# Splitting the last row tile's attention product into two column halves, and starting the first chunk's edge-weight pipeline one step earlier

A Trainium2 kernel in raw Bass, reviewed for correctness before it was run.

## The reference

~~~python
import numpy as np
import jax
import jax.numpy as jnp
def _softmax(x, axis=-1):
    return jax.nn.softmax(x, axis=axis)
def _gelu(x):
    return jax.nn.gelu(x, approximate=True)
def _silu(x):
    return jax.nn.silu(x)
def _sigmoid(x):
    return jax.nn.sigmoid(x)
def _layernorm(x, axis=-1, eps=1e-05):
    m = jnp.mean(x, axis=axis, keepdims=True)
    v = jnp.var(x, axis=axis, keepdims=True)
    return (x - m) / jnp.sqrt(v + eps)
def _scatter_add(tgt, idx, src, axis=0):
    return tgt.at[idx].add(src)
def _segment_sum(src, seg, n):
    return jax.ops.segment_sum(src, seg, n)
kernel_name = 'mk_adj_preln_d1_adj_r2_ff9b28'
def setup_inputs(seed: int=0):
    np.random.seed(seed)
    _w = jnp.asarray
    def _rec_inputs():
        import jax
        import jax.numpy as jnp
        _gk = jax.random.key(seed)
        x = -0.0005963 + 1.001 * jax.random.normal(jax.random.fold_in(_gk, 1), (2048, 256), jnp.float32)
        _w = (1.0 + jnp.arange(2048, dtype=jnp.float32)) ** (-0.5)
        _w = _w / _w.mean()
        _pij = jnp.clip(0.0078125 * _w[:, None] * _w[None, :], 0.0, 1.0)
        _a = jax.random.uniform(jax.random.fold_in(_gk, 2), (2048, 2048)) < _pij
        _af = _a.astype(jnp.float32)
        adj = _af
        return (x, adj)
    x, adj = _rec_inputs()
    def _L0_gnn_setup():
        import jax, jax.numpy as jnp
        import numpy as np
        N = 3072
        D_IN = 256
        D_OUT = 256
        DENSITY = 0.005
        key = jax.random.key(seed)
        ks = jax.random.split(key, 12)
        x = jax.random.normal(ks[0], (N, D_IN), dtype=jnp.float32)
        adj_a = (jax.random.uniform(ks[1], (N, N)) < DENSITY).astype(jnp.float32)
        adj_b = (jax.random.uniform(ks[2], (N, N)) < DENSITY).astype(jnp.float32)
        W_sa = jax.random.normal(ks[3], (D_IN, D_OUT), dtype=jnp.float32) * (1.414 / np.sqrt(D_IN + D_OUT))
        a_sa = jax.random.normal(ks[4], (1, 2 * D_OUT), dtype=jnp.float32) * (1.414 / np.sqrt(1 + 2 * D_OUT))
        stdv = 1.0 / np.sqrt(D_OUT)
        W_gcnb = jax.random.uniform(ks[5], (D_IN, D_OUT), minval=-stdv, maxval=stdv, dtype=jnp.float32)
        b_gcnb = jax.random.uniform(ks[6], (D_OUT,), minval=-stdv, maxval=stdv, dtype=jnp.float32)
        s = 1.0 / np.sqrt(2 * D_IN)
        Wa = jax.random.uniform(ks[7], (1, 2 * D_IN), minval=-s, maxval=s, dtype=jnp.float32)
        ba = jax.random.uniform(ks[8], (1,), minval=-s, maxval=s, dtype=jnp.float32)
        Wb = jax.random.uniform(ks[9], (1, 2 * D_IN), minval=-s, maxval=s, dtype=jnp.float32)
        bb = jax.random.uniform(ks[10], (1,), minval=-s, maxval=s, dtype=jnp.float32)
        return {'x': x, 'adj_a': adj_a, 'adj_b': adj_b, 'W_sa': W_sa, 'a_sa': a_sa, 'W_gcnb': W_gcnb, 'b_gcnb': b_gcnb, 'Wa': Wa, 'ba': ba, 'Wb': Wb, 'bb': bb}
    _L0_gnn_all = _L0_gnn_setup()
    _L0_gnn_in = {k: v for k, v in _L0_gnn_all.items() if k in ('W_sa', 'a_sa', 'W_gcnb', 'b_gcnb', 'Wa', 'ba', 'Wb', 'bb')}
    del _L0_gnn_all
    return {'x': x, 'adj': adj, 'L0_gnn_W_sa': _L0_gnn_in['W_sa'], 'L0_gnn_a_sa': _L0_gnn_in['a_sa'], 'L0_gnn_W_gcnb': _L0_gnn_in['W_gcnb'], 'L0_gnn_b_gcnb': _L0_gnn_in['b_gcnb'], 'L0_gnn_Wa': _L0_gnn_in['Wa'], 'L0_gnn_ba': _L0_gnn_in['ba'], 'L0_gnn_Wb': _L0_gnn_in['Wb'], 'L0_gnn_bb': _L0_gnn_in['bb']}
def reference(x, adj, L0_gnn_W_sa, L0_gnn_a_sa, L0_gnn_W_gcnb, L0_gnn_b_gcnb, L0_gnn_Wa, L0_gnn_ba, L0_gnn_Wb, L0_gnn_bb):
    import jax
    import jax.numpy as jnp
    def _L0_gnn_ref(x, adj_a, adj_b, W_sa, a_sa, W_gcnb, b_gcnb, Wa, ba, Wb, bb):
        import jax, jax.numpy as jnp
        import numpy as np
        N = 3072
        D_IN = 256
        D_OUT = 256
        DENSITY = 0.005
        type_sum_a = adj_a @ x
        type_sum_b = adj_b @ x
        attn_a = jax.nn.sigmoid(jnp.concatenate([type_sum_a, x], axis=1) @ Wa.T + ba)
        attn_b = jax.nn.sigmoid(jnp.concatenate([type_sum_b, x], axis=1) @ Wb.T + bb)
        h = x @ W_sa
        Hd = h.shape[1]
        s_left = h @ a_sa[0, :Hd]
        s_right = h @ a_sa[0, Hd:]
        scores = s_left[:, None] + s_right[None, :]
        e = jnp.where(adj_a != 0, jnp.exp(-jax.nn.leaky_relu(scores, 0.01)), 0.0)
        attn = e / (jnp.sum(e, axis=1, keepdims=True) + 1e-05)
        x_a = attn @ h
        x_b = adj_b @ (x @ W_gcnb) + b_gcnb
        return jax.nn.sigmoid(attn_a * x_a + attn_b * x_b)
    h = jnp.maximum(_layernorm(x, axis=-1), 0.0)
    x = x + _L0_gnn_ref(h, adj, adj, L0_gnn_W_sa, L0_gnn_a_sa, L0_gnn_W_gcnb, L0_gnn_b_gcnb, L0_gnn_Wa, L0_gnn_ba, L0_gnn_Wb, L0_gnn_bb)
    return x
_drawn_inputs = setup_inputs
def setup_inputs(seed=0):
    import zlib
    import numpy as np
    out = dict(_drawn_inputs(seed))
    spreads = {}
    factors = {'L0_gnn_W_sa': 2.942, 'L0_gnn_a_sa': 8.0, 'L0_gnn_b_gcnb': 23.426, 'L0_gnn_Wa': 4.262}
    for name, (base, spread) in spreads.items():
        noise = np.random.default_rng([zlib.crc32(name.encode()), seed]).standard_normal(out[name].shape)
        drawn = base * np.exp(spread * noise) if base else spread * noise
        out[name] = jnp.asarray(drawn.astype(out[name].dtype))
    for name, factor in factors.items():
        out[name] = (out[name] * factor).astype(out[name].dtype)
    return out
~~~

## The kernel before

This version passed the check below.

~~~python
from contextlib import ExitStack
import math
import concourse.bass as bass
from concourse import mybir
F32 = mybir.dt.float32
F16 = mybir.dt.float16
I32 = mybir.dt.int32
ALU = mybir.AluOpType
ACT = mybir.ActivationFunctionType
P = 128
N = 2048
D = 256
NT = N // P
KT = D // P
GT = 4
NG = NT // GT
CW = 256
NCH = N // CW
TPC = CW // P
NP = NT // 2
HALF = NP // 2
RING = 4
LAG = 2
BANK = 512
WB = 3
H0_SCALE = 2.0 ** 11
W_SCALE = 2.0 ** 5
PROD = H0_SCALE * W_SCALE
MV_SCALE = 2.0 ** 4
E_SCALE = 2.0 ** 15
FAR = 60000.0
LN_EPS = 1e-5
SUM_EPS = 1e-5
SLOPE = 0.01
MAGIC = float(0x5f3759df)
SL, SR, UA, UB, CA, CB = range(6)
NX = 6
C_AVEC, C_GATE, C_BAB, C_BIAS = 0, 4, 12, 14
C_WT = C_BIAS + D
C_END = C_WT + KT * D
def build(nc, x, adj_t, weights, consts, out):
    with ExitStack() as ctx:
        def sb(name, shape, dt):
            return ctx.enter_context(nc.sbuf_tensor(name, shape, dt))
        def sem(name):
            return ctx.enter_context(nc.semaphore(name))
        ps = ctx.enter_context(nc.psum_tensor("ps", [P, 8, BANK], F32))
        w_sb = sb("w_sb", [P, KT, 2, D], F32)
        c_sb = sb("c_sb", [P, C_END], F32)
        w_hi = sb("w_hi", [P, KT, 2, D], F16)
        w_lo = sb("w_lo", [P, KT, 2, D], F16)
        wx = sb("wx", [P, KT, NX], F32)
        wx_hi = sb("wx_hi", [P, KT, NX], F16)
        wx_lo = sb("wx_lo", [P, KT, NX], F16)
        ident = sb("ident", [P, P], F32)
        log_e = sb("log_e", [P, 1], F32)
        x_sb = sb("x_sb", [P, NT, D], F32)
        stats = sb("stats", [P, NT, 6], F32)
        mean_var = sb("mean_var", [P, NT, 2], F32)
        var_s = sb("var_s", [P, NT], F32)
        half_bits = sb("half_bits", [P, NT], F32)
        guess = sb("guess", [P, NT], F32)
        shift = sb("shift", [P, NT], F32)
        ratio = sb("ratio", [P, NT], F32)
        newton = sb("newton", [P, NT], F32)
        corr = sb("corr", [P, NT], F32)
        xn = sb("xn", [P, 2, GT, D], F32)
        h0t_hi = sb("h0t_hi", [P, KT, N], F16)
        h0t_lo = sb("h0t_lo", [P, KT, N], F16)
        mv_hi = sb("mv_hi", [P, NT, 2, D + 2], F16)
        mv_lo = sb("mv_lo", [P, NT, 2, D + 2], F16)
        exs = sb("exs", [P, NT, NX], F32)
        factor_r = sb("factor_r", [P, NT], F32)
        factor_l = sb("factor_l", [P, NT], F32)
        scale_a = sb("scale_a", [P, NT], F32)
        scale_b = sb("scale_b", [P, NT], F32)
        columns = sb("columns", [P, NT, 3], F32)
        eps_col = sb("eps_col", [P, NT], F32)
        gate_c = sb("gate_c", [P, NT, 2], F32)
        sl_row = sb("sl_row", [P, N], F32)
        adj16 = sb("adj16", [P, 2, NT, CW], F16)
        far = sb("far", [P, 2, 2 * HALF, CW], F16)
        e_raw = sb("e_raw", [P, RING, 2, CW], F32)
        e_hi = sb("e_hi", [P, NT, CW], F16)
        e_lo = sb("e_lo", [P, NT, CW], F16)
        gate_in = sb("gate_in", [P, 2, TPC, 2], F32)
        gate_t = sb("gate_t", [P, 2, TPC, 2], F32)
        gate_b = sb("gate_b", [P, 2, TPC], F32)
        den = sb("den", [P, 2, TPC], F32)
        rden = sb("rden", [P, 2, TPC], F32)
        weight_a = sb("weight_a", [P, 2, TPC], F32)
        part_b = sb("part_b", [P, TPC, D], F32)
        gated_b = sb("gated_b", [P, 2, TPC, D], F32)
        logit = sb("logit", [P, TPC, D], F32)
        res = sb("res", [P, 2, TPC, D], F32)
        w_landed = sem("w_landed")
        c_landed = sem("c_landed")
        x_landed = [sem(f"x_landed{g}") for g in range(NG)]
        adj_landed = [[sem(f"adj_landed{s}{h}") for h in range(2)] for s in range(2)]
        ident_ready = sem("ident_ready")
        consts_ready = sem("consts_ready")
        wl_product = sem("wl_product")
        wx_scaled = sem("wx_scaled")
        wx_high = sem("wx_high")
        wx_ready = sem("wx_ready")
        w_high = sem("w_high")
        w_ready = sem("w_ready")
        stats_done = sem("stats_done")
        moments_done = sem("moments_done")
        var_scaled = sem("var_scaled")
        bits_halved = sem("bits_halved")
        guess_ready = sem("guess_ready")
        shift_ready = sem("shift_ready")
        newton_step = sem("newton_step")
        corr_ready = sem("corr_ready")
        normed = sem("normed")
        last_normed = sem("last_normed")
        xh_ready = sem("xh_ready")
        turned = sem("turned")
        h0t_high = sem("h0t_high")
        h0t_ready = sem("h0t_ready")
        narrow_product = sem("narrow_product")
        exs_ready = sem("exs_ready")
        factors_done = sem("factors_done")
        scales_ready = sem("scales_ready")
        columns_scaled = sem("columns_scaled")
        columns_high = sem("columns_high")
        narrow_ready = sem("narrow_ready")
        sl_turned = sem("sl_turned")
        sl_ready = sem("sl_ready")
        wide_product = sem("wide_product")
        wide_high = sem("wide_high")
        wide_ready = sem("wide_ready")
        far_ready = sem("far_ready")
        z_done = sem("z_done")
        exp_done = sem("exp_done")
        e_high = sem("e_high")
        e_ready = sem("e_ready")
        pair_used = sem("pair_used")
        b_done = sem("b_done")
        last_tile_done = sem("last_tile_done")
        gate_arg = sem("gate_arg")
        b_read = sem("b_read")
        gate_tanh = sem("gate_tanh")
        gate_b_done = sem("gate_b_done")
        b_gated = sem("b_gated")
        den_done = sem("den_done")
        rden_done = sem("rden_done")
        weight_done = sem("weight_done")
        a_read = sem("a_read")
        tanh_done = sem("tanh_done")
        res_ready = sem("res_ready")
        res_free = [sem(f"res_free{s}") for s in range(2)]
        wt_sb = c_sb[:, C_WT:C_END].rearrange("p (k d) -> p k d", k=KT)
        def t_bank(g, k):
            return ps[:, 2 * (g % 2) + k, :]
        def wide_bank(t):
            return ps[:, 4 + t % WB, :].rearrange("p (m d) -> p m d", m=2)
        narrow_bank = ps[:, 7, 0:8 * NT].rearrange("p (t n) -> p t n", n=8)
        wl_bank = ps[:, 7, 8 * NT:8 * NT + 2 * KT].rearrange("p (k n) -> p k n", k=KT)
        def a_bank(s, q):
            return ps[:, 4 * s + q, 0:D + 1]
        def b_bank(s, q):
            return ps[:, 4 * s + TPC + q, 0:D + 2]
        block = ctx.enter_context(nc.Block())
        @block.sync
        def _(sp):
            for g in range(NG):
                sp.dma_start(x_sb[:, g * GT:(g + 1) * GT, :], x[:, g * GT:(g + 1) * GT, :]).then_inc(x_landed[g], 16)
            with sp.Fori(0, NCH // 2 - 1) as r:
                for s in range(2):
                    c = r * 2 + s
                    sp.wait_ge(res_ready, c + 1)
                    sp.dma_start(out[:, bass.ds(c * TPC, TPC), :], res[:, s, :, :]).then_inc(res_free[s], 16)
            sp.wait_ge(res_ready, NCH - 1)
            sp.dma_start(out[:, NT - 2 * TPC:NT - TPC, :], res[:, 0, :, :]).then_inc(res_free[0], 16)
            for q in range(TPC):
                sp.wait_ge(res_ready, NCH + q)
                sp.dma_start(out[:, NT - TPC + q, :], res[:, 1, q, :]).then_inc(res_free[1], 16)
            for s in range(2):
                sp.wait_ge(res_free[s], 16 + 16 * (NCH // 2 + s * (TPC - 1)))
        @block.gpsimd
        def _(pool):
            def load_adj(s, c):
                for half in range(2):
                    js = slice(half * NT // 2, (half + 1) * NT // 2)
                    pool.dma_start(adj16[:, s, js, :], adj_t[bass.ds(c, 1), :, js, :])\
                        .then_inc(adj_landed[s][half], 16)
            def correct(g):
                ts = slice(g * GT, (g + 1) * GT)
                u, n, y = ratio[:, ts], newton[:, ts], corr[:, ts]
                step = g * 11
                pool.wait_ge(guess_ready, g + 1)
                pool.tensor_tensor(n, guess[:, ts], guess[:, ts], ALU.mult).then_inc(newton_step, 1)
                pool.wait_ge(newton_step, step + 1)
                pool.tensor_tensor(u, n, var_s[:, ts], ALU.mult).then_inc(newton_step, 1)
                pool.wait_ge(newton_step, step + 2)
                pool.tensor_scalar(y, u, -0.5, 1.5, ALU.mult, ALU.add).then_inc(newton_step, 1)
                for i in range(2):
                    step = g * 11 + 3 + 4 * i
                    pool.wait_ge(newton_step, step)
                    pool.tensor_tensor(n, y, y, ALU.mult).then_inc(newton_step, 1)
                    pool.wait_ge(newton_step, step + 1)
                    pool.tensor_tensor(n, n, u, ALU.mult).then_inc(newton_step, 1)
                    pool.wait_ge(newton_step, step + 2)
                    pool.tensor_scalar(n, n, -0.5, 1.5, ALU.mult, ALU.add).then_inc(newton_step, 1)
                    pool.wait_ge(newton_step, step + 3)
                    pool.tensor_tensor(y, y, n, ALU.mult).then_inc(newton_step, 1)
                pool.wait_ge(newton_step, g * 11 + 11)
                pool.tensor_scalar(scale_b[:, ts], y, MV_SCALE / PROD, None, ALU.mult).then_inc(corr_ready, 1)
            pool.memset(ident[:, :], 0.0).then_inc(ident_ready, 1)
            pool.wait_ge(ident_ready, 1)
            pool.affine_select(out=ident[:, :], in_=ident[:, :], compare_op=ALU.not_equal, fill=1.0,
                               base=0, pattern=[[-1, P]], channel_multiplier=1).then_inc(ident_ready, 1)
            pool.wait_ge(c_landed, 16)
            pool.tensor_scalar(wx[:, :, UA:UA + 4], c_sb[:, C_GATE:C_GATE + 4 * KT].rearrange("p (k n) -> p k n", k=KT),
                               W_SCALE, None, ALU.mult).then_inc(wx_scaled, 1)
            pool.wait_ge(wx_scaled, 2)
            pool.tensor_copy(wx_hi[:, :, :], wx[:, :, :]).then_inc(wx_high, 1)
            pool.wait_ge(wx_high, 1)
            pool.tensor_tensor(wx_lo[:, :, :], wx[:, :, :], wx_hi[:, :, :], ALU.subtract).then_inc(wx_ready, 1)
            correct(0)
            correct(1)
            pool.wait_ge(x_landed[NG - 1], 16)
            load_adj(0, 0)
            correct(2)
            load_adj(1, 1)
            correct(3)
            pool.wait_ge(factors_done, NG)
            pool.tensor_scalar(columns[:, :, 0], factor_r[:, :], MV_SCALE, None, ALU.mult)
            pool.tensor_scalar(columns[:, :, 1:3], exs[:, :, UA:UA + 2], MV_SCALE, None, ALU.mult).then_inc(columns_scaled, 1)
            pool.tensor_scalar(eps_col[:, :], factor_l[:, :], SUM_EPS * E_SCALE * MV_SCALE, None, ALU.mult)
            for m in range(2):
                pool.tensor_scalar(gate_c[:, :, m], exs[:, :, CA + m], c_sb[:, C_BAB + m:C_BAB + m + 1], None, ALU.add)
            pool.wait_ge(columns_scaled, 1)
            pool.tensor_copy(mv_hi[:, :, 0, D], columns[:, :, 0])
            pool.tensor_copy(mv_hi[:, :, 1, D:D + 2], columns[:, :, 1:3]).then_inc(columns_high, 1)
            pool.wait_ge(columns_high, 1)
            pool.tensor_tensor(mv_lo[:, :, 0, D], columns[:, :, 0], mv_hi[:, :, 0, D], ALU.subtract)
            pool.tensor_tensor(mv_lo[:, :, 1, D:D + 2], columns[:, :, 1:3], mv_hi[:, :, 1, D:D + 2], ALU.subtract)\
                .then_inc(narrow_ready, 1)
            for g in range(NG):
                if g < NG - 1:
                    pool.wait_ge(normed, (g + 1) * GT)
                else:
                    pool.wait_ge(last_normed, GT)
                xs = x_sb[:, g * GT:(g + 1) * GT, :]
                pool.tensor_scalar(xs, xs, 0.5, None, ALU.add).then_inc(xh_ready, 1)
            with pool.Fori(0, NCH // 2 - 1) as r:
                for s in range(2):
                    c = r * 2 + s
                    pool.wait_ge(b_done, (c + 1) * TPC)
                    pool.wait_ge(far_ready, (c + 1) * 2)
                    load_adj(s, c + 2)
        def dve_far(dve, c, s, half, landed):
            dve.wait_ge(adj_landed[s][half], landed)
            if not isinstance(c, int) or c >= 1:
                dve.wait_ge(z_done, c * NP - NP + (half + 1) * HALF)
            js = slice(half * 2 * HALF, (half + 1) * 2 * HALF)
            dve.tensor_scalar(far[:, half, :, :], adj16[:, s, js, :], -FAR, FAR, ALU.mult, ALU.add)\
                .then_inc(far_ready, 1)
        def dve_z(dve, c, p):
            if not isinstance(c, int) or c * NP + p >= RING:
                dve.wait_ge(e_ready, c * NP + p - RING + 1)
            for u in range(2):
                j = 2 * p + u
                ins = dve.scalar_tensor_tensor(out=e_raw[:, p % RING, u, :], in0=sl_row[:, bass.ds(c * CW, CW)],
                                               scalar=exs[:, j, SR:SR + 1], in1=far[:, p // HALF, j % (2 * HALF), :],
                                               op0=ALU.add, op1=ALU.max)
            ins.then_inc(z_done, 1)
        def act_exp(act, p, n):
            act.wait_ge(z_done, n + 1)
            act.activation(e_raw[:, p % RING, :, :], e_raw[:, p % RING, :, :], ACT.Exp,
                           bias=log_e[:, 0:1], scale=SLOPE - 1.0).then_inc(exp_done, 1)
        def act_high(act, p, n):
            if not isinstance(n, int) or n >= NP:
                act.wait_ge(pair_used, n - NP + 1)
            act.wait_ge(exp_done, n + 1)
            act.activation(e_hi[:, 2 * p:2 * p + 2, :], e_raw[:, p % RING, :, :], ACT.Copy).then_inc(e_high, 1)
        def dve_low(dve, p, n):
            dve.wait_ge(e_high, n + 1)
            dve.tensor_tensor(e_lo[:, 2 * p:2 * p + 2, :], e_raw[:, p % RING, :, :],
                              e_hi[:, 2 * p:2 * p + 2, :], ALU.subtract).then_inc(e_ready, 1)
        def dve_part_b(dve, c, s):
            dve.wait_ge(b_done, c * TPC + TPC)
            bank = ps[:, 4 * s + TPC:4 * s + 2 * TPC, :]
            dve.scalar_tensor_tensor(out=gate_in[:, s, :, :], in0=bank[:, :, D:D + 2], scalar=1.0 / MV_SCALE,
                                     in1=gate_c[:, bass.ds(c * TPC, TPC), :], op0=ALU.mult, op1=ALU.add).then_inc(gate_arg, 1)
            if not isinstance(c, int) or c >= 1:
                dve.wait_ge(b_gated, c * TPC)
            bias = c_sb[:, C_BIAS:C_BIAS + D].rearrange("p (o d) -> p o d", o=1).broadcast_to([P, TPC, D])
            dve.scalar_tensor_tensor(out=part_b[:, :, :], in0=bank[:, :, 0:D], scalar=1.0 / MV_SCALE,
                                     in1=bias, op0=ALU.mult, op1=ALU.add).then_inc(b_read, 1)
        def act_gates(act, c, s):
            act.wait_ge(gate_arg, c + 1)
            act.activation(gate_t[:, s, :, :], gate_in[:, s, :, :], ACT.Tanh, scale=0.5).then_inc(gate_tanh, 1)
        def dve_gate_b(dve, c, s):
            dve.wait_ge(gate_tanh, c + 1)
            dve.tensor_scalar(gate_b[:, s, :], gate_t[:, s, :, 1], 1.0, None, ALU.add).then_inc(gate_b_done, 1)
        def act_gated_b(act, c, s):
            act.wait_ge(b_read, c + 2)
            act.wait_ge(gate_b_done, c + 1)
            for q in range(TPC):
                act.activation(gated_b[:, s, q, :], part_b[:, q, :], ACT.Copy, scale=gate_b[:, s, q:q + 1]).then_inc(b_gated, 1)
        def dve_den(dve, c, s, q, nq, n):
            if nq == TPC:
                dve.wait_ge(pair_used, (c + 1) * NP)
            else:
                dve.wait_ge(last_tile_done, q + 1)
            dve.tensor_tensor(den[:, s, q:q + nq], ps[:, 4 * s + q:4 * s + q + nq, D], eps_col[:, bass.ds(c * TPC + q, nq)],
                              ALU.add).then_inc(den_done, 1)
        def dve_rden(dve, s, q, nq, n):
            dve.wait_ge(den_done, n + 1)
            dve.reciprocal(rden[:, s, q:q + nq], den[:, s, q:q + nq]).then_inc(rden_done, 1)
        def dve_weight_a(dve, c, s, q, nq, n):
            dve.wait_ge(rden_done, n + 1)
            dve.wait_ge(gate_tanh, c + 1)
            dve.scalar_tensor_tensor(out=weight_a[:, s, q:q + nq], in0=gate_t[:, s, q:q + nq, 0], scalar=1.0,
                                     in1=rden[:, s, q:q + nq], op0=ALU.add, op1=ALU.mult).then_inc(weight_done, 1)
        def dve_logit(dve, c, s, q, nq, n):
            dve.wait_ge(weight_done, n + 1)
            for qq in range(q, q + nq):
                dve.wait_ge(b_gated, c * TPC + qq + 1)
                ins = dve.scalar_tensor_tensor(out=logit[:, qq, :], in0=a_bank(s, qq)[:, 0:D], scalar=weight_a[:, s, qq:qq + 1],
                                               in1=gated_b[:, s, qq, :], op0=ALU.mult, op1=ALU.add)
            ins.then_inc(a_read, 1)
        def act_tanh(act, q, nq, n):
            act.wait_ge(a_read, n + 2)
            act.activation(logit[:, q:q + nq, :], logit[:, q:q + nq, :], ACT.Tanh, scale=0.25).then_inc(tanh_done, 1)
        def dve_result(dve, c, s, q, nq, n, stores):
            dve.wait_ge(tanh_done, n + 1)
            dve.wait_ge(res_free[s], 16 * stores + 16)
            dve.scalar_tensor_tensor(out=res[:, s, q:q + nq, :], in0=logit[:, q:q + nq, :], scalar=0.5,
                                     in1=x_sb[:, bass.ds(c * TPC + q, nq), :], op0=ALU.mult, op1=ALU.add).then_inc(res_ready, 1)
        @block.scalar
        def _(act):
            act.dma_start(c_sb[:, :], consts).then_inc(c_landed, 16)
            act.dma_start(w_sb[:, :, :, :], weights).then_inc(w_landed, 16)
            def norm(g):
                act.wait_ge(shift_ready, g + 1)
                if g >= 2:
                    act.wait_ge(turned, g - 1)
                for t in range(g * GT, (g + 1) * GT):
                    act.activation(xn[:, g % 2, t % GT, :], x_sb[:, t, :], ACT.Identity, bias=shift[:, t:t + 1],
                                   scale=guess[:, t:t + 1]).then_inc(normed, 1)
            def relu_high(g):
                act.wait_ge(turned, g + 1)
                for k in range(KT):
                    act.activation(h0t_hi[:, k, g * GT * P:(g + 1) * GT * P], t_bank(g, k), ACT.Relu).then_inc(h0t_high, 1)
            def factors(g):
                ts = slice(g * GT, (g + 1) * GT)
                act.wait_ge(exs_ready, g + 1)
                act.activation(factor_r[:, ts], exs[:, ts, SR], ACT.Exp, scale=-SLOPE)
                act.activation(factor_l[:, ts], exs[:, ts, SL], ACT.Exp, scale=SLOPE).then_inc(factors_done, 1)
            def wide_highs(g, half):
                act.wait_ge(scales_ready, g + 1)
                for t in range(g * GT + 2 * half, g * GT + 2 * half + 2):
                    act.wait_ge(wide_product, t + 1)
                    act.activation(mv_hi[:, t, 0, 0:D], wide_bank(t)[:, 0, :], ACT.Copy, scale=scale_a[:, t:t + 1])
                    act.activation(mv_hi[:, t, 1, 0:D], wide_bank(t)[:, 1, :], ACT.Copy, scale=scale_b[:, t:t + 1])\
                        .then_inc(wide_high, 1)
            def sl_rows(first, last, bank):
                cols = slice(first * CW, (last + 1) * CW)
                act.wait_ge(sl_turned, last + 1)
                act.activation(sl_row[:, cols], bank, ACT.Copy).then_inc(sl_ready, 1)
            def chunk0_w(p):
                act_exp(act, p, p)
                if p:
                    act_high(act, p - 1, p - 1)
            norm(0)
            act.wait_ge(wl_product, 1)
            act.activation(wx[:, :, 0:2], wl_bank, ACT.Copy, scale=W_SCALE).then_inc(wx_scaled, 1)
            act.wait_ge(w_landed, 16)
            for k in range(KT):
                act.activation(w_hi[:, k, :, :], w_sb[:, k, :, :], ACT.Copy, scale=W_SCALE).then_inc(w_high, 1)
            relu_high(0)
            norm(1)
            relu_high(1)
            factors(0)
            norm(2)
            act.wait_ge(consts_ready, 1)
            wide_highs(0, 0)
            factors(1)
            wide_highs(0, 1)
            relu_high(2)
            wide_highs(1, 0)
            factors(2)
            sl_rows(0, 0, ps[:, 0, 0:CW])
            wide_highs(1, 1)
            relu_high(3)
            wide_highs(2, 0)
            chunk0_w(0)
            factors(3)
            wide_highs(2, 1)
            chunk0_w(1)
            wide_highs(3, 0)
            chunk0_w(2)
            sl_rows(1, 1, ps[:, 0, CW:2 * CW])
            for b in range(1, NCH // 2):
                sl_rows(2 * b, 2 * b + 1, ps[:, b, :])
            wide_highs(3, 1)
            for p in range(3, NP):
                chunk0_w(p)
            def step(c, s, whole):
                for p in range(NP):
                    n = c * NP + p
                    act_exp(act, p, n)
                    act_high(act, (p - 1) % NP, n - 1)
                    if p == 1:
                        act_gates(act, c - 1, 1 - s)
                    if p == 4:
                        act_gated_b(act, c - 1, 1 - s)
                    if whole and p == 5:
                        act_tanh(act, 0, TPC, c - 2)
            step(1, 1, False)
            with act.Fori(0, NCH // 2 - 1) as r:
                for s in range(2):
                    step(r * 2 + s + 2, s, True)
            act_high(act, NP - 1, NCH * NP - 1)
            act_tanh(act, 0, TPC, NCH - 2)
            act_gates(act, NCH - 1, 1)
            act_gated_b(act, NCH - 1, 1)
            for q in range(TPC):
                act_tanh(act, q, 1, NCH - 1 + q)
        @block.vector
        def _(dve):
            for s in range(2):
                dve.engine_nop().then_inc(res_free[s], 16)
            dve.memset(log_e[:, :], math.log(E_SCALE)).then_inc(consts_ready, 1)
            def moments(g):
                dve.wait_ge(x_landed[g], 16)
                for t in range(g * GT, (g + 1) * GT):
                    dve.bn_stats(stats[:, t, :], x_sb[:, t, :]).then_inc(stats_done, 1)
                for t in range(g * GT, (g + 1) * GT):
                    dve.wait_ge(stats_done, t + 1)
                    dve.bn_aggr(mean_var[:, t, :], stats[:, t, :]).then_inc(moments_done, 1)
            def guesses(g):
                ts = slice(g * GT, (g + 1) * GT)
                dve.wait_ge(moments_done, (g + 1) * GT)
                dve.tensor_scalar(var_s[:, ts], mean_var[:, ts, 1], LN_EPS, H0_SCALE ** -2, ALU.add, ALU.mult).then_inc(var_scaled, 1)
                dve.wait_ge(var_scaled, g + 1)
                dve.tensor_scalar(half_bits[:, ts].bitcast(I32), var_s[:, ts].bitcast(I32), 1, None,
                                  ALU.logical_shift_right).then_inc(bits_halved, 1)
                dve.wait_ge(bits_halved, g + 1)
                dve.tensor_scalar(guess[:, ts].bitcast(I32), half_bits[:, ts].bitcast(I32), -1.0, MAGIC,
                                  ALU.mult, ALU.add).then_inc(guess_ready, 1)
                dve.wait_ge(guess_ready, g + 1)
                dve.scalar_tensor_tensor(out=shift[:, ts], in0=mean_var[:, ts, 0], scalar=-1.0, in1=guess[:, ts],
                                         op0=ALU.mult, op1=ALU.mult).then_inc(shift_ready, 1)
            def norm(g):
                dve.wait_ge(shift_ready, g + 1)
                if g >= 2:
                    dve.wait_ge(turned, g - 1)
                for t in range(g * GT, (g + 1) * GT):
                    dve.tensor_scalar(xn[:, g % 2, t % GT, :], x_sb[:, t, :], guess[:, t:t + 1], shift[:, t:t + 1],
                                      ALU.mult, ALU.add).then_inc(last_normed, 1)
            def relu_low(g):
                for k in range(KT):
                    cols = slice(g * GT * P, (g + 1) * GT * P)
                    dve.wait_ge(h0t_high, g * KT + k + 1)
                    dve.scalar_tensor_tensor(out=h0t_lo[:, k, cols], in0=t_bank(g, k), scalar=0.0,
                                             in1=h0t_hi[:, k, cols], op0=ALU.max, op1=ALU.subtract).then_inc(h0t_ready, 1)
            def narrow_results(g):
                ts = slice(g * GT, (g + 1) * GT)
                dve.wait_ge(narrow_product, g + 1)
                dve.wait_ge(corr_ready, g + 1)
                cb = corr[:, ts].rearrange("p (t o) -> p t o", o=1).broadcast_to([P, GT, NX])
                dve.scalar_tensor_tensor(out=exs[:, ts, :], in0=narrow_bank[:, ts, 0:NX], scalar=1.0 / PROD, in1=cb,
                                         op0=ALU.mult, op1=ALU.mult).then_inc(exs_ready, 1)
            def row_scales(g):
                ts = slice(g * GT, (g + 1) * GT)
                dve.wait_ge(factors_done, g + 1)
                dve.tensor_tensor(scale_a[:, ts], factor_r[:, ts], scale_b[:, ts], ALU.mult).then_inc(scales_ready, 1)
            def wide_lows(g, half):
                dve.wait_ge(scales_ready, g + 1)
                for t in range(g * GT + 2 * half, g * GT + 2 * half + 2):
                    dve.wait_ge(wide_high, t + 1)
                    dve.scalar_tensor_tensor(out=mv_lo[:, t, 0, 0:D], in0=wide_bank(t)[:, 0, :], scalar=scale_a[:, t:t + 1],
                                             in1=mv_hi[:, t, 0, 0:D], op0=ALU.mult, op1=ALU.subtract)
                    dve.scalar_tensor_tensor(out=mv_lo[:, t, 1, 0:D], in0=wide_bank(t)[:, 1, :], scalar=scale_b[:, t:t + 1],
                                             in1=mv_hi[:, t, 1, 0:D], op0=ALU.mult, op1=ALU.subtract).then_inc(wide_ready, 1)
            def chunk0_w(p):
                if p % HALF == 0:
                    dve_far(dve, 0, 0, p // HALF, 16)
                    dve.wait_ge(far_ready, p // HALF + 1)
                if p == 0:
                    dve.wait_ge(sl_ready, 1)
                dve.wait_ge(exs_ready, 2 * p // GT + 1)
                dve_z(dve, 0, p)
                if p >= LAG:
                    dve_low(dve, p - LAG, p - LAG)
            moments(0)
            guesses(0)
            moments(1)
            guesses(1)
            for k in range(KT):
                dve.wait_ge(w_high, k + 1)
                dve.scalar_tensor_tensor(out=w_lo[:, k, :, :], in0=w_sb[:, k, :, :], scalar=W_SCALE,
                                         in1=w_hi[:, k, :, :], op0=ALU.mult, op1=ALU.subtract).then_inc(w_ready, 1)
            relu_low(0)
            moments(2)
            narrow_results(0)
            guesses(2)
            row_scales(0)
            relu_low(1)
            moments(3)
            guesses(3)
            wide_lows(0, 0)
            narrow_results(1)
            wide_lows(0, 1)
            row_scales(1)
            relu_low(2)
            norm(3)
            wide_lows(1, 0)
            narrow_results(2)
            wide_lows(1, 1)
            row_scales(2)
            relu_low(3)
            chunk0_w(0)
            wide_lows(2, 0)
            narrow_results(3)
            chunk0_w(1)
            wide_lows(2, 1)
            row_scales(3)
            chunk0_w(2)
            wide_lows(3, 0)
            chunk0_w(3)
            wide_lows(3, 1)
            for p in range(4, NP):
                chunk0_w(p)
            def step(c, s, landed, whole, stores):
                for p in range(NP):
                    if p % HALF == 0:
                        dve_far(dve, c, s, p // HALF, landed)
                        dve.wait_ge(far_ready, c * 2 + p // HALF + 1)
                    dve_z(dve, c, p)
                    dve_low(dve, (p - LAG) % NP, c * NP + p - LAG)
                    if p == 0:
                        dve_part_b(dve, c - 1, 1 - s)
                    if p == 2:
                        dve_gate_b(dve, c - 1, 1 - s)
                    if whole and p == 0:
                        dve_den(dve, c - 2, s, 0, TPC, c - 2)
                    if whole and p == 1:
                        dve_rden(dve, s, 0, TPC, c - 2)
                    if whole and p == 2:
                        dve_weight_a(dve, c - 2, s, 0, TPC, c - 2)
                    if whole and p == 3:
                        dve_logit(dve, c - 2, s, 0, TPC, c - 2)
                    if whole and p == 6:
                        dve_result(dve, c - 2, s, 0, TPC, c - 2, stores)
            dve.wait_ge(wide_ready, NT)
            dve.engine_nop().then_inc(a_read, 1)
            dve.engine_nop().then_inc(b_read, 1)
            dve.wait_ge(sl_ready, 1 + NCH // 2)
            dve.wait_ge(narrow_ready, 1)
            step(1, 1, 16, False, 0)
            dve.wait_ge(xh_ready, NG)
            with dve.Fori(0, NCH // 2 - 1) as r:
                for s in range(2):
                    step(r * 2 + s + 2, s, r * 16 + 32, True, r)
            for p in range(NP - LAG, NP):
                dve_low(dve, p, NCH * NP - NP + p)
            last = NCH - 1
            dve_den(dve, last - 1, 0, 0, TPC, last - 1)
            dve_rden(dve, 0, 0, TPC, last - 1)
            dve_weight_a(dve, last - 1, 0, 0, TPC, last - 1)
            dve_logit(dve, last - 1, 0, 0, TPC, last - 1)
            dve_part_b(dve, last, 1)
            dve_result(dve, last - 1, 0, 0, TPC, last - 1, NCH // 2 - 1)
            dve_gate_b(dve, last, 1)
            for q in range(TPC):
                dve_den(dve, last, 1, q, 1, last + q)
                dve_rden(dve, 1, q, 1, last + q)
                dve_weight_a(dve, last, 1, q, 1, last + q)
                dve_logit(dve, last, 1, q, 1, last + q)
                dve_result(dve, last, 1, q, 1, last + q, NCH // 2 - 1)
        @block.tensor
        def _(pe):
            pe.wait_ge(c_landed, 16)
            for k in range(KT):
                for m in range(KT):
                    ins = pe.matmul(wl_bank[:, k, :], wt_sb[:, m, k * P:(k + 1) * P],
                                    c_sb[:, C_AVEC + 2 * m:C_AVEC + 2 * m + 2], start=(m == 0), stop=(m == KT - 1))
            ins.then_inc(wl_product, 1)
            three = [(k, a, b) for k in range(KT) for a, b in ((0, 0), (0, 1), (1, 0))]
            h0t = (h0t_hi, h0t_lo)
            def turn(g):
                if g >= 2:
                    pe.wait_ge(h0t_ready, (g - 1) * KT)
                for t in range(GT):
                    if g < NG - 1:
                        pe.wait_ge(normed, g * GT + t + 1)
                    else:
                        pe.wait_ge(last_normed, t + 1)
                    for k in range(KT):
                        ins = pe.transpose(t_bank(g, k)[:, t * P:(t + 1) * P], xn[:, g % 2, t, k * P:(k + 1) * P], ident[:, :])
                ins.then_inc(turned, 1)
            def narrow(g):
                pe.wait_ge(h0t_ready, (g + 1) * KT)
                if g:
                    pe.wait_ge(exs_ready, g)
                for t in range(g * GT, (g + 1) * GT):
                    for i, (k, a, b) in enumerate(three):
                        ins = pe.matmul(narrow_bank[:, t, 0:NX], h0t[a][:, k, t * P:(t + 1) * P],
                                        (wx_hi, wx_lo)[b][:, k, :], start=(i == 0), stop=(i == len(three) - 1))
                ins.then_inc(narrow_product, 1)
            def sl_rows(c):
                bank = ps[:, c // 2, (c % 2) * CW:(c % 2 + 1) * CW]
                pe.wait_ge(exs_ready, c * TPC // GT + 1)
                pe.wait_ge(h0t_ready, (NG if c else 3) * KT)
                if c == 1:
                    pe.wait_ge(sl_ready, 1)
                for q in range(TPC):
                    ins = pe.transpose(bank[:, q * P:(q + 1) * P], exs[:, c * TPC + q, SL:SL + 1].broadcast_to([P, P]),
                                       ident[:, :])
                ins.then_inc(sl_turned, 1)
            def wide(g, half):
                for t in range(g * GT + 2 * half, g * GT + 2 * half + 2):
                    if t >= WB:
                        pe.wait_ge(wide_ready, t - WB + 1)
                    for i, (k, a, b) in enumerate(three):
                        ins = pe.matmul(wide_bank(t), h0t[a][:, k, t * P:(t + 1) * P],
                                        (w_hi, w_lo)[b][:, k, :, :], start=(i == 0), stop=(i == len(three) - 1))
                    ins.then_inc(wide_product, 1)
            pe.wait_ge(ident_ready, 2)
            turn(0)
            turn(1)
            pe.wait_ge(wx_ready, 1)
            narrow(0)
            pe.wait_ge(w_ready, KT)
            wide(0, 0)
            narrow(1)
            wide(0, 1)
            turn(2)
            wide(1, 0)
            narrow(2)
            sl_rows(0)
            wide(1, 1)
            turn(3)
            wide(2, 0)
            narrow(3)
            wide(2, 1)
            wide(3, 0)
            for c in range(1, NCH):
                sl_rows(c)
            wide(3, 1)
            pe.wait_ge(sl_ready, 1 + NCH // 2)
            pe.wait_ge(narrow_ready, 1)
            def adj_products(c, s, q):
                for j in range(NT):
                    if isinstance(c, int) and c == 0 and q == 0:
                        pe.wait_ge(wide_ready, j + 1)
                    cols = slice(q * P, (q + 1) * P)
                    pe.matmul(b_bank(s, q), adj16[:, s, j, cols], mv_hi[:, j, 1, :], start=(j == 0), stop=False)
                    ins = pe.matmul(b_bank(s, q), adj16[:, s, j, cols], mv_lo[:, j, 1, :], start=False, stop=(j == NT - 1))
                ins.then_inc(b_done, 1)
            def w_products(s, q, j):
                cols = slice(q * P, (q + 1) * P)
                pe.matmul(a_bank(s, q), e_hi[:, j, cols], mv_lo[:, j, 0, 0:D + 1], start=(j == 0), stop=False)
                pe.matmul(a_bank(s, q), e_hi[:, j, cols], mv_hi[:, j, 0, 0:D + 1], start=False, stop=False)
                return pe.matmul(a_bank(s, q), e_lo[:, j, cols], mv_hi[:, j, 0, 0:D + 1], start=False, stop=(j == NT - 1))
            def chunk(c, s, landed):
                if not isinstance(c, int) or c >= 1:
                    pe.wait_ge(b_read, c)
                for half in range(2):
                    pe.wait_ge(adj_landed[s][half], landed)
                for q in range(TPC):
                    adj_products(c, s, q)
                if not isinstance(c, int) or c >= 1:
                    pe.wait_ge(a_read, c)
                if isinstance(c, int) and c == NCH - 1:
                    for q in range(TPC):
                        for j in range(NT):
                            if q == 0 and j % 2 == 0:
                                pe.wait_ge(e_ready, c * NP + j // 2 + 1)
                            ins = w_products(s, q, j)
                        ins.then_inc(last_tile_done, 1)
                    return
                for j in range(NT):
                    if j % 2 == 0:
                        pe.wait_ge(e_ready, c * NP + j // 2 + 1)
                    for q in range(TPC):
                        ins = w_products(s, q, j)
                    if j % 2 == 1:
                        ins.then_inc(pair_used, 1)
            chunk(0, 0, 16)
            with pe.Fori(0, NCH // 2 - 1) as r:
                chunk(r * 2 + 1, 1, r * 16 + 16)
                chunk(r * 2 + 2, 0, r * 16 + 32)
            chunk(NCH - 1, 1, 16 * NCH // 2)
def kernel(x, adj, L0_gnn_W_sa, L0_gnn_a_sa, L0_gnn_W_gcnb, L0_gnn_b_gcnb, L0_gnn_Wa, L0_gnn_ba, L0_gnn_Wb, L0_gnn_bb):
    import numpy as np
    import concourse.bacc as bacc
    from concourse.bass_utils import run_bass_kernel_spmd
    x, adj, w_sa, a_sa, w_g, b_g, w_a, b_a, w_b, b_b = (np.asarray(a) for a in (
        x, adj, L0_gnn_W_sa, L0_gnn_a_sa, L0_gnn_W_gcnb, L0_gnn_b_gcnb, L0_gnn_Wa, L0_gnn_ba, L0_gnn_Wb, L0_gnn_bb))
    weights = np.stack([w_sa, w_g]).reshape(2, KT, P, D).transpose(2, 1, 0, 3)
    wt = w_sa.T.reshape(KT, P, D).transpose(1, 0, 2).reshape(P, KT * D)
    a_vec = a_sa.reshape(2, KT, P).transpose(2, 1, 0).reshape(P, 2 * KT)
    halves = np.stack([w_a.reshape(2, D)[0], w_b.reshape(2, D)[0], w_a.reshape(2, D)[1], w_b.reshape(2, D)[1]])
    gates = halves.reshape(4, KT, P).transpose(2, 1, 0).reshape(P, 4 * KT)
    rows = [np.broadcast_to(v.reshape(1, -1), (P, v.size)) for v in (b_a, b_b, b_g)]
    consts = np.concatenate([a_vec, gates, *rows, wt], axis=1)
    x_l = x.reshape(NT, P, D).transpose(1, 0, 2)
    adj_t = adj.reshape(NCH, CW, NT, P).transpose(0, 3, 2, 1)
    arrays = {"x": x_l, "adj_t": adj_t, "weights": weights, "consts": consts}
    arrays = {f"in_{k}": np.ascontiguousarray(v) for k, v in arrays.items()}
    nc = bacc.Bacc("TRN2", target_bir_lowering=False, num_devices=1)
    args = [nc.dram_tensor(k, v.shape, mybir.dt.from_np(v.dtype), kind="ExternalInput").ap() for k, v in arrays.items()]
    out = nc.dram_tensor("out", (P, NT, D), F32, kind="ExternalOutput").ap()
    build(nc, *args, out)
    got = run_bass_kernel_spmd(nc, [arrays], core_ids=[0])
    return np.asarray(got.results[0]["out"]).transpose(1, 0, 2).reshape(N, D)
~~~

## The change

The change shortens the tail and the start-up of the kernel. At the tail, the last 128-row tile's attention product is computed as two 128-column halves in two PSUM banks. The half that carries the denominator column goes first, so its logit, tanh, residual and store overlap the second half's matmuls. At start-up, the first `chunk0_w` steps on ScalarE and VectorE move one slot earlier among the wide-projection steps, so chunk 0's exponentials come earlier in code order.

~~~diff
--- before.py
+++ after.py
@@ -161,8 +161,10 @@
         def a_bank(s, q):
             return ps[:, 4 * s + q, 0:D + 1]
         def b_bank(s, q):
             return ps[:, 4 * s + TPC + q, 0:D + 2]
+        last_halves = (slice(D // 2, D), slice(0, D // 2))
+        last_banks = (4 + TPC - 1, TPC - 1)
         block = ctx.enter_context(nc.Block())
         @block.sync
         def _(sp):
             for g in range(NG):
@@ -173,13 +175,15 @@
                     sp.wait_ge(res_ready, c + 1)
                     sp.dma_start(out[:, bass.ds(c * TPC, TPC), :], res[:, s, :, :]).then_inc(res_free[s], 16)
             sp.wait_ge(res_ready, NCH - 1)
             sp.dma_start(out[:, NT - 2 * TPC:NT - TPC, :], res[:, 0, :, :]).then_inc(res_free[0], 16)
-            for q in range(TPC):
-                sp.wait_ge(res_ready, NCH + q)
-                sp.dma_start(out[:, NT - TPC + q, :], res[:, 1, q, :]).then_inc(res_free[1], 16)
-            for s in range(2):
-                sp.wait_ge(res_free[s], 16 + 16 * (NCH // 2 + s * (TPC - 1)))
+            sp.wait_ge(res_ready, NCH)
+            sp.dma_start(out[:, NT - 2, :], res[:, 1, 0, :]).then_inc(res_free[1], 16)
+            for k, cols in enumerate(last_halves):
+                sp.wait_ge(res_ready, NCH + 1 + k)
+                sp.dma_start(out[:, NT - 1, cols], res[:, 1, 1, cols]).then_inc(res_free[1], 16)
+            sp.wait_ge(res_free[0], 16 + 16 * (NCH // 2))
+            sp.wait_ge(res_free[1], 16 + 16 * (NCH // 2 + 2))
         @block.gpsimd
         def _(pool):
             def load_adj(s, c):
                 for half in range(2):
@@ -323,16 +327,22 @@
                 dve.wait_ge(b_gated, c * TPC + qq + 1)
                 ins = dve.scalar_tensor_tensor(out=logit[:, qq, :], in0=a_bank(s, qq)[:, 0:D], scalar=weight_a[:, s, qq:qq + 1],
                                                in1=gated_b[:, s, qq, :], op0=ALU.mult, op1=ALU.add)
             ins.then_inc(a_read, 1)
-        def act_tanh(act, q, nq, n):
+        def dve_logit_half(dve, bank, cols, done):
+            dve.wait_ge(weight_done, NCH + 1)
+            dve.wait_ge(b_gated, NT)
+            dve.wait_ge(last_tile_done, done)
+            dve.scalar_tensor_tensor(out=logit[:, TPC - 1, cols], in0=bank[:, cols], scalar=weight_a[:, 1, TPC - 1:TPC],
+                                     in1=gated_b[:, 1, TPC - 1, cols], op0=ALU.mult, op1=ALU.add).then_inc(a_read, 1)
+        def act_tanh(act, q, nq, n, cols=slice(0, D)):
             act.wait_ge(a_read, n + 2)
-            act.activation(logit[:, q:q + nq, :], logit[:, q:q + nq, :], ACT.Tanh, scale=0.25).then_inc(tanh_done, 1)
-        def dve_result(dve, c, s, q, nq, n, stores):
+            act.activation(logit[:, q:q + nq, cols], logit[:, q:q + nq, cols], ACT.Tanh, scale=0.25).then_inc(tanh_done, 1)
+        def dve_result(dve, c, s, q, nq, n, stores, cols=slice(0, D)):
             dve.wait_ge(tanh_done, n + 1)
             dve.wait_ge(res_free[s], 16 * stores + 16)
-            dve.scalar_tensor_tensor(out=res[:, s, q:q + nq, :], in0=logit[:, q:q + nq, :], scalar=0.5,
-                                     in1=x_sb[:, bass.ds(c * TPC + q, nq), :], op0=ALU.mult, op1=ALU.add).then_inc(res_ready, 1)
+            dve.scalar_tensor_tensor(out=res[:, s, q:q + nq, cols], in0=logit[:, q:q + nq, cols], scalar=0.5,
+                                     in1=x_sb[:, bass.ds(c * TPC + q, nq), cols], op0=ALU.mult, op1=ALU.add).then_inc(res_ready, 1)
         @block.scalar
         def _(act):
             act.dma_start(c_sb[:, :], consts).then_inc(c_landed, 16)
             act.dma_start(w_sb[:, :, :, :], weights).then_inc(w_landed, 16)
@@ -386,21 +396,22 @@
             wide_highs(1, 0)
             factors(2)
             sl_rows(0, 0, ps[:, 0, 0:CW])
             wide_highs(1, 1)
+            chunk0_w(0)
             relu_high(3)
             wide_highs(2, 0)
-            chunk0_w(0)
+            chunk0_w(1)
             factors(3)
             wide_highs(2, 1)
-            chunk0_w(1)
+            chunk0_w(2)
             wide_highs(3, 0)
-            chunk0_w(2)
+            chunk0_w(3)
             sl_rows(1, 1, ps[:, 0, CW:2 * CW])
             for b in range(1, NCH // 2):
                 sl_rows(2 * b, 2 * b + 1, ps[:, b, :])
             wide_highs(3, 1)
-            for p in range(3, NP):
+            for p in range(4, NP):
                 chunk0_w(p)
             def step(c, s, whole):
                 for p in range(NP):
                     n = c * NP + p
@@ -419,10 +430,11 @@
             act_high(act, NP - 1, NCH * NP - 1)
             act_tanh(act, 0, TPC, NCH - 2)
             act_gates(act, NCH - 1, 1)
             act_gated_b(act, NCH - 1, 1)
-            for q in range(TPC):
-                act_tanh(act, q, 1, NCH - 1 + q)
+            act_tanh(act, 0, 1, NCH - 1)
+            for k, cols in enumerate(last_halves):
+                act_tanh(act, 1, 1, NCH + k, cols)
         @block.vector
         def _(dve):
             for s in range(2):
                 dve.engine_nop().then_inc(res_free[s], 16)
@@ -446,14 +458,13 @@
                                   ALU.mult, ALU.add).then_inc(guess_ready, 1)
                 dve.wait_ge(guess_ready, g + 1)
                 dve.scalar_tensor_tensor(out=shift[:, ts], in0=mean_var[:, ts, 0], scalar=-1.0, in1=guess[:, ts],
                                          op0=ALU.mult, op1=ALU.mult).then_inc(shift_ready, 1)
-            def norm(g):
-                dve.wait_ge(shift_ready, g + 1)
-                if g >= 2:
-                    dve.wait_ge(turned, g - 1)
-                for t in range(g * GT, (g + 1) * GT):
-                    dve.tensor_scalar(xn[:, g % 2, t % GT, :], x_sb[:, t, :], guess[:, t:t + 1], shift[:, t:t + 1],
+            def norm_last():
+                dve.wait_ge(shift_ready, NG)
+                dve.wait_ge(turned, NG - 2)
+                for t in range(NT - GT, NT):
+                    dve.tensor_scalar(xn[:, (NG - 1) % 2, t % GT, :], x_sb[:, t, :], guess[:, t:t + 1], shift[:, t:t + 1],
                                       ALU.mult, ALU.add).then_inc(last_normed, 1)
             def relu_low(g):
                 for k in range(KT):
                     cols = slice(g * GT * P, (g + 1) * GT * P)
@@ -509,25 +520,26 @@
             narrow_results(1)
             wide_lows(0, 1)
             row_scales(1)
             relu_low(2)
-            norm(3)
+            norm_last()
             wide_lows(1, 0)
             narrow_results(2)
+            chunk0_w(0)
             wide_lows(1, 1)
             row_scales(2)
             relu_low(3)
-            chunk0_w(0)
+            chunk0_w(1)
             wide_lows(2, 0)
             narrow_results(3)
-            chunk0_w(1)
+            chunk0_w(2)
             wide_lows(2, 1)
             row_scales(3)
-            chunk0_w(2)
+            chunk0_w(3)
             wide_lows(3, 0)
-            chunk0_w(3)
+            chunk0_w(4)
             wide_lows(3, 1)
-            for p in range(4, NP):
+            for p in range(5, NP):
                 chunk0_w(p)
             def step(c, s, landed, whole, stores):
                 for p in range(NP):
                     if p % HALF == 0:
@@ -568,14 +580,19 @@
             dve_logit(dve, last - 1, 0, 0, TPC, last - 1)
             dve_part_b(dve, last, 1)
             dve_result(dve, last - 1, 0, 0, TPC, last - 1, NCH // 2 - 1)
             dve_gate_b(dve, last, 1)
-            for q in range(TPC):
-                dve_den(dve, last, 1, q, 1, last + q)
-                dve_rden(dve, 1, q, 1, last + q)
-                dve_weight_a(dve, last, 1, q, 1, last + q)
-                dve_logit(dve, last, 1, q, 1, last + q)
-                dve_result(dve, last, 1, q, 1, last + q, NCH // 2 - 1)
+            dve_den(dve, last, 1, 0, 1, last)
+            dve_rden(dve, 1, 0, 1, last)
+            dve_weight_a(dve, last, 1, 0, 1, last)
+            dve_logit(dve, last, 1, 0, 1, last)
+            dve_result(dve, last, 1, 0, 1, last, NCH // 2 - 1)
+            dve_den(dve, last, 1, 1, 1, last + 1)
+            dve_rden(dve, 1, 1, 1, last + 1)
+            dve_weight_a(dve, last, 1, 1, 1, last + 1)
+            for k, cols in enumerate(last_halves):
+                dve_logit_half(dve, ps[:, last_banks[k], :], cols, 2 + k)
+                dve_result(dve, last, 1, 1, 1, last + 1 + k, NCH // 2 - 1, cols)
         @block.tensor
         def _(pe):
             pe.wait_ge(c_landed, 16)
             for k in range(KT):
@@ -669,13 +686,26 @@
                     adj_products(c, s, q)
                 if not isinstance(c, int) or c >= 1:
                     pe.wait_ge(a_read, c)
                 if isinstance(c, int) and c == NCH - 1:
-                    for q in range(TPC):
+                    for j in range(NT):
+                        if j % 2 == 0:
+                            pe.wait_ge(e_ready, c * NP + j // 2 + 1)
+                        ins = w_products(s, 0, j)
+                    ins.then_inc(last_tile_done, 1)
+                    for k, cols in enumerate(last_halves):
+                        if k == 1:
+                            pe.wait_ge(a_read, NCH)
+                            width = D // 2
+                        else:
+                            width = D // 2 + 1
+                        cols = slice(cols.start, cols.start + width)
+                        bank = ps[:, last_banks[k], cols]
                         for j in range(NT):
-                            if q == 0 and j % 2 == 0:
-                                pe.wait_ge(e_ready, c * NP + j // 2 + 1)
-                            ins = w_products(s, q, j)
+                            i1 = slice(P, 2 * P)
+                            pe.matmul(bank, e_hi[:, j, i1], mv_lo[:, j, 0, cols], start=(j == 0), stop=False)
+                            pe.matmul(bank, e_hi[:, j, i1], mv_hi[:, j, 0, cols], start=False, stop=False)
+                            ins = pe.matmul(bank, e_lo[:, j, i1], mv_hi[:, j, 0, cols], start=False, stop=(j == NT - 1))
                         ins.then_inc(last_tile_done, 1)
                     return
                 for j in range(NT):
                     if j % 2 == 0:
~~~

## The check

The check is the build for the chip, then a run in the instruction-level simulator with its race detector on. The run must end, and the outputs must be finite and agree with the reference within bounds. The ways it can end:

A. it passes
B. a data race: two accesses to the same memory (SBUF, PSUM or DRAM) that nothing orders, a PSUM bank conflict among them
C. a semaphore race: a wait that different increments can meet, or an increment or clear that is not ordered with a wait and can change what the wait sees
D. deadlock or hang: instructions wait on each other for ever, whether the build finds the cycle, the simulator stops, or the run times out
E. NaN or inf turns up in an output or on the way
F. wrong values: finite, but they differ from the reference by more than the check allows
G. a read of memory that was never written or still holds another tile's data, or an access out of bounds
H. the build refuses the kernel: no space, an operand or instruction that the hardware rules do not allow, or a check of the builder such as low-precision accumulation
I. the chip stops the program with an error

## The review, before the run

**PSUM banks of the split tail (most exposed).** `last_banks = (4 + TPC - 1, TPC - 1)` is (5, 1).
- Half 0 writes bank 5, columns 128:257. Half 1 writes bank 1, columns 0:128.
- Bank 5 was last read by chunk 5's logit. `a_read` starts at 1 from the nop and reaches c+2 after chunk c, so `pe.wait_ge(a_read, c)` with c=7 covers chunk 5.
- Bank 1 is `a_bank(0, 1)`, still read by chunk 6's `dve_den` and `dve_logit`. `pe.wait_ge(a_read, NCH)` asks for 8, which is chunk 6's logit. The denominator read precedes it through `den_done`, `rden_done` and `weight_done`.
- While PE fills bank 5, VectorE reads bank 4 or chunk 6's banks 0 and 1. While PE fills bank 1, it reads bank 5. No bank is shared.

**Can that new PE wait hang?** Chunk 6's logit needs `pair_used` 56, `gate_tanh` 7 and `b_gated` 14. All come from chunk 6's products and ACT `step(7)`. VectorE finishes its last two `dve_low` calls first, and these need `act_high` at n=63, whose wait is `pair_used` 56. None depends on the halves.

**Column mapping and written bits.** Each half uses the same `cols` for PSUM and for `mv_hi`/`mv_lo`. Half 0's width of 129 includes column 256, which `dve_den(dve, last, 1, 1, 1, last + 1)` reads from bank 5. Each group starts at j=0 and stops on its last matmul. Nothing unwritten is read, and the order of sums per element is unchanged.

**Tail counts.**
- `last_tile_done`: 1 for tile 0, then 2 and 3. `dve_den` with q=1 waits for 2, and the half logits wait for 2 and 3.
- `weight_done`: 7 chunks, then 8 and 9. The halves wait for `NCH + 1` = 9.
- `b_gated` ends at 16, which is `NT`.
- `a_read`: 9, 10, 11 against `act_tanh` waits n+2 of 9, 10, 11.
- `tanh_done`: 8, 9, 10 against 8, 9, 10.
- `res_ready`: 8, 9, 10 against SP waits `NCH` and `NCH + 1 + k`.
- `res_free[1]`: 16 + 3·16 + 3·16 = 112 against `16 + 16 * (NCH // 2 + 2)` = 112. `res_free[0]` is 80 against 80. The result's wait for 64 is met in full before any last-chunk store is issued.

**Halves in flight.** ACT's tanh on `logit[:, 1:2, 128:256]` ends before VectorE writes columns 0:128, because `dve_result` for the first half waits for its `tanh_done`. The first half's store can overlap the second half's write of `res`. The bytes and the output columns are disjoint.

**Edge weights.** Tile 0's loop waits for `e_ready` up to 64, so the halves need no wait of their own.

**Earlier chunk 0: order across engines.**
- VectorE `chunk0_w(0)` needs `sl_ready` 1. ACT's `sl_rows(0, 0, ...)` follows `factors(2)`, which needs `exs_ready` 3 from `narrow_results(2)`, already issued on VectorE. PE's `sl_rows(0)` precedes `wide(1, 1)`, so it does not need the delayed `wide_lows(1, 1)`.
- ACT `chunk0_w(0)` needs `z_done` 1 and follows `wide_highs(1, 1)`. That needs `wide_product` 8, whose PE waits stop at `wide_ready` 5, while `wide_lows(1, 0)` gives 6.
- VectorE `chunk0_w(2)` needs `e_high` 1 from ACT `chunk0_w(1)`, which precedes `factors(3)`. `chunk0_w(3)` needs ACT `chunk0_w(2)`.
- VectorE `chunk0_w(4)` needs `e_high` 3 from ACT `chunk0_w(3)`, `e_ready` 1 and `exs_ready` 3. All precede it.
- ACT `wide_highs(3, 1)` needs `wide_lows(3, 0)`, which VectorE runs before `chunk0_w(4)`.
- `adj_landed[0][0]` comes from a Pool load issued before `correct(2)`. VectorE can stall there but cannot form a cycle.

**Earlier chunk 0: data.** `sl_row` columns 0:256, `exs`, `far` and the `e_raw` ring keep their waits. The ranges `4..7` on ACT and `5..7` on VectorE neither drop nor repeat a pair.

**Other.** `norm_last` equals the old `norm(3)`: shift 4, `turned` 2, slot 1. Shapes and dtypes are legal.

Least trusted: the reuse of bank 1 for the second half, which rests on one wait value. That value is right.

A 93%, B 2%, C 1%, D 2%, E 0%, F 1%, G 0%, H 1%, I 0%.
Forecast: A.

## The result

The version passed the check.

## Which parts matter

Each of these was run through the same check:

- the change without its part at lines 572 to 677 (from `for q in range(TPC):`) of the kernel before: deadlocked ("DeadlockException: Deadlock detected! / simulate(): machine quiescent with 6 timeline(s) still parked — deadlock: /   core 0 I-2346: parked on DeviceAcquire { device: Engine { engine: Activation, component: WAIT_STAGE }, role: OTHER, parts: DeviceParts { mask: 65535, mode: 0 } }")

## Why

**The left-out run.** The part at lines 572 to 677 covers the VectorE tail and the PE tail. Without it, both return to whole tiles, while ScalarE and SP keep the halves.

- `a_read` then stops at 10: one from the nop, seven from chunks 0 to 6, and two from the old `for q in range(TPC):`.
- ScalarE still makes three last tanh calls, with n of 7, 8 and 9, and `act.wait_ge(a_read, n + 2)` asks for 9, 10 and 11. Nothing is left on VectorE to supply the eleventh increment.
- SP is stuck as well. `sp.wait_ge(res_ready, NCH + 1 + k)` asks for 10 at k=1, while the old tail ends at 9.

The tool reports a parked Activation timeline, which agrees. The printed message does not name the instruction's line, so its place rests on this count. In the full change VectorE makes the eleventh `a_read` and the tenth `res_ready`, and every wait has its increment.

**Bank 1 used for the second half.** Chunk 6's tile 1 accumulates in `a_bank(0, 1)`, which is bank 1, and VectorE reads it late. The earlier `pe.wait_ge(a_read, c)` with c=7 reaches no further than chunk 5. `pe.wait_ge(a_read, NCH)` asks for 8, which is chunk 6's logit. The denominator read comes before that logit through `den_done`, `rden_done` and `weight_done`.
- Without this wait, PE would write bank 1 with no order against chunk 6's reads (not run).
- A wait for 11 would never end. That increment belongs to the second half's logit, which waits for `last_tile_done` 3, and PE raises it only after the second half's matmuls (not run).

**Which half goes first.** `last_halves` puts columns 128:256 first, and `width = D // 2 + 1` adds column 256, the denominator. `dve_den(dve, last, 1, 1, 1, last + 1)` waits for `last_tile_done` 2 and reads bank 5, where that half lies. Doing columns 0:128 first, with the extra column left to the second half, would let the read go ahead before this tile's denominator existed (not run).

**Two banks rather than one.** VectorE reads bank 5 while PE fills bank 1. With both halves in bank 5, PE would write the bank under VectorE's read unless a further wait were added (not run).

**Shared row buffers.** The halves of `logit` and `res` are disjoint columns. The first store may therefore be in flight while the second half is written. SP's final wait on `res_free[1]` is the full 112, so an early arrival from one store cannot stand in for another.

**Earlier chunk 0.** VectorE's first `chunk0_w(0)` now sits after `narrow_results(2)` and needs `sl_ready` 1. ScalarE raises that in `sl_rows(0, 0, ps[:, 0, 0:CW])`, after `factors(2)`, which waits for `exs_ready` 3 from `narrow_results(2)`. One slot earlier on VectorE, ahead of `narrow_results(2)`, would close a cycle: VectorE waiting for `sl_ready`, ScalarE for `exs_ready` (not run). The wide stages also advance: `wide_highs(1, 1)` needs `wide_product` 8, and PE reaches it with `wide_ready` 5, while `wide_lows(1, 0)` has already given 6.

**What is not settled.** No run isolates the start-up shift, the bank choice, the order of the halves or the new `a_read` wait. For these the evidence is the pass of the whole change plus the counts. No timing is shown, so whether the tail or the start became shorter is open.

## On a chip

The pass does not show that the halves save time. Each half store moves 128 fp32 values, 512 bytes per partition, which the Trainium skill's "DMA: Bandwidth & Descriptors" page gives as the minimum for line rate. Whether VectorE's reads stay clear of PE's writes on silicon rests on the code's semaphore order and separate banks; no chip run is shown.

## The review in hindsight

The forecast was right. The deciding step was "`pe.wait_ge(a_read, NCH)` asks for 8, which is chunk 6's logit", together with the check that nothing chunk 6's logit needs comes from the halves. The tail count "`a_read`: 9, 10, 11 against `act_tanh` waits n+2 of 9, 10, 11" is one that the left-out run bears on: with whole tiles on VectorE the 11 is never reached.

Two listings were incomplete. For the time when PE fills bank 5, the review gave VectorE's reads as "bank 4 or chunk 6's banks 0 and 1" and left out `dve_part_b(dve, last, 1)`, which reads banks 6 and 7. For the time when PE fills bank 1, it gave bank 5, though no wait keeps VectorE from still reading bank 4 for tile 0, or banks 6 and 7, at that point. Banks 4, 6 and 7 are not written by either half, so its conclusion that no bank is shared still holds.

The start-up shift was traced in code order on three engines, which, with the pass of the whole change, is the only support that part has.

## What to carry to other kernels

When a step is split into more pieces, recount every semaphore along the chain on all engines: here a version with halves on ScalarE and SP but whole tiles on VectorE and PE deadlocked. When a piece moves into a PSUM bank that belongs to other work, find that bank's last reader and check that the wait value names that reader; the Trainium skill's "PSUM — Partial Sum Buffer" page says to guard by bank and quadrant, not by address. When a pipeline stage is moved earlier, follow each of its waits to the producer's place in code order.
